# A change to a kernel

A Trainium2 kernel in raw Bass. Each change is traced through the code before it is run; then its result is given, and at the end why.

## The inputs

From the reference program:

~~~python
kernel_name = 'mk_xattn_ffn_d2_seqx_r8_12bbb5'
~~~

The reference program's inputs, by name, type and shape:

~~~text
x: float32 [4, 512, 128]
ctx_1024: float32 [4, 32, 128]
L0_xattn_ln_m_g: float32 [128]
L0_xattn_ln_m_b: float32 [128]
L0_xattn_ln_l_g: float32 [128]
L0_xattn_ln_l_b: float32 [128]
L0_xattn_Wq: float32 [128, 1024]
L0_xattn_Wkv: float32 [128, 2048]
L0_xattn_Wout: float32 [1024, 128]
L0_ffn_router_w: float32 [128, 8]
L0_ffn_router_b: float32 [8]
L0_ffn_w1: float32 [8, 128, 1024]
L0_ffn_w2: float32 [8, 512, 128]
L1_xattn_w_q: float32 [128, 128]
L1_xattn_w_kv: float32 [128, 16]
L1_xattn_w_concat: float32 [128, 128]
L1_ffn_Wr: float32 [128, 8]
L1_ffn_Wg: float32 [8, 128, 256]
L1_ffn_Wu: float32 [8, 128, 256]
L1_ffn_Wd: float32 [8, 256, 128]
~~~

## The kernel

This version passes the check below. Parts that the changes do not touch are left out, as marked.

~~~python
from contextlib import ExitStack
import concourse.bass as bass
from concourse import mybir
F32 = mybir.dt.float32
F32R = mybir.dt.float32r
I32 = mybir.dt.int32
U32 = mybir.dt.uint32
ALU = mybir.AluOpType
ACT = mybir.ActivationFunctionType
AX = mybir.AxisListType
P = 128
BANK = 512
EPS = 1e-5
class Steps:
    def __init__(self, sem, names):
        self.sem, self.names = sem, names
    def at(self, run, name):
        return self.sem, run * len(self.names) + self.names.index(name) + 1
# ... lines 19 to 28 left out
def build(nc, x, ctx, lnm_g, lnm_b, lnl_g, lnl_b, Wq, Wkv, Wout, rw, rb, w1, w2, cq, ckv, cc, Wr, Wg, Wu, Wd, out):
    B, S, D = x.shape
    M = ctx.shape[1]
# ... lines 32 to 34 left out
    E = rw.shape[1]
# ... lines 36 to 38 left out
    DC = D // HC
    TPB = S // P
    NT = B * TPB
    KT = S // P
    TOPS_OF = TPB + 1
    PAIRS = H // 2
    N = B * S
# ... lines 46 to 53 stand in the diff
    ALL = B * PAIRS
    assert D == P and B * M == P and S == BANK and HC * M == BANK
    with ExitStack() as stack:
        def sb(name, *shape, dt=F32):
            return stack.enter_context(nc.sbuf_tensor(name, [P, *shape], dt))
        def sem(name):
            return stack.enter_context(nc.semaphore(name))
        X = sb("X", NT, D)
        NRM = sb("NRM", TPB, ROW)
        WC = sb("WC", 4, D)
# ... lines 64 to 94 left out
        PSUMS = sb("PSUMS", 2, 2, S)
# ... lines 96 to 98 left out
        SPREAD_F = PT[:, 2, 0, :].rearrange("p (a n) -> p a n", a=GROUP)
        MINUS_F = PT[:, 2, 1, 0:P]
        SPREAD = sb("SPREAD", GROUP, P, dt=F32R)
        OT = sb("OT", OTS, S)
        RW = sb("RW", 2, E)
        RB = sb("RB", E)
        RBT = RB[:, :].unsqueeze(1).broadcast_to([P, TPB, E])
        TIE = sb("TIE", TPB, E)
        ROUT = sb("ROUT", 2, 6, TPB, E)
        RSM = sb("RSM", 2, 8, TPB)
        FILL = sb("FILL", TPB)
        PLACE = sb("PLACE", 2, 3, TPB, E)
        SLOT = sb("SLOT", 2, 2, TPB, dt=I32)
# ... lines 112 to 118 stand in the diff
        TAB = sb("TAB", 4, E)
        ROW_OF = sb("ROW_OF", TILES_D, dt=I32)
        DONE = sb("DONE", E)
        NEXT = sb("NEXT", E)
        LINB = sb("LINB", TILES_D)
# ... lines 124 to 128 left out
        with ExitStack() as first:
            def sb1(name, *shape):
                return first.enter_context(nc.sbuf_tensor(name, [P, *shape], F32R))
# ... lines 132 to 165 left out
        TOKEN_INTS = PSUMS[:, 0, 0, E * NT:E * NT + NT].bitcast(I32)
        NORMS = [BIG[:, 2, i * TPB * ROW:(i + 1) * TPB * ROW] for i in range(2 * B - 1)]
        NORM = [NORMS[b].rearrange("p (t n) -> p t n", t=TPB) for b in range(B)]
        NORM2 = [NORMS[B + b].rearrange("p (t n) -> p t n", t=TPB) for b in range(B - 1)] + [NRM[:, :, :]]
# ... lines 170 to 189 left out
        CONST = Steps(sem("consts"), ["ident0", "ident", "half", "ones", "empty0", "empty", "topt", "minus0", "rows0", "spread0",
# ... lines 191 to 193 left out
        s_jp = sem("jp")
# ... lines 195 to 199 left out
        LN = Steps(sem("ln"), ["stats", "aggr"])
        LNP = Steps(sem("ln_pool"), ["eps", "less", "rstd", "bias"])
        s_nrm = sem("normed")
        LNB = [Steps(sem(f"ln_{b}"), ["stats", "aggr"]) for b in range(B)]
        LNBP = [Steps(sem(f"ln_pool_{b}"), ["eps", "less", "rstd", "bias"]) for b in range(B)]
# ... lines 205 to 211 left out
        CTD = Steps(sem("ctx_dve"), ["ct", "low", "raw"])
        s_cth = sem("ctx_high")
        XTD = Steps(sem("features_dve"), ["feat", "low"])
# ... lines 215 to 224 left out
        s_sc, s_exp = sem("scores"), sem("exps")
# ... lines 226 to 230 left out
        R0 = ["xf", "logits", "top", "eq", "tie", "first", "hot", "diff", "run0", "run1", "run2", "run3", "place",
              "share", "slotf", "slot", "sum", "rc", "row0", "wt0"]
        R1 = ["logits", "top", "eq", "tie", "first", "hot", "rest", "top2", "eq2", "tie2", "first2", "hot2",
              "both", "diff", "den", "wt0", "wt1", "run0", "run1", "run2", "run3", "place", "share", "slotf", "slot"]
        RD0 = Steps(sem("route_b_dve"), R0)
        RP0 = Steps(sem("route_b_pe"), ["logits", "count"])
        s_re0 = sem("route_b_exp")
# ... lines 238 to 248 stand in the diff
        s_gu, s_sil, s_hid = sem("gate_up"), sem("silu"), sem("hidden")
        s_dn, s_ysc = sem("down"), sem("scaled")
        CMASKS = Steps(sem("masks"), ["one", "from", "head", "topc", "minus0", "minus1", "minus2", "minus3", "minus4"])
        CD = Steps(sem("kv_dve"), ["wk", "ctrep", "krep", "vrep", "mask4"])
        CP = Steps(sem("kv_pe"), ["k", "v"])
        s_kb, s_vb = sem("kb"), sem("vb")
        s_taken = [sem("taken_b"), sem("taken_d")]
        CPP = [Steps(sem(f"c_pe{b}"), ["turn", "q", "top", "topturn", "scores", "sums", "pv", "made"]) for b in range(B)]
        CPA = [Steps(sem(f"c_act{b}"), ["feat", "q", "toprow", "exp0", "exp1"]) for b in range(B)]
        CPD = [Steps(sem(f"c_dve{b}"), ["top0", "top1", "rec", "normed"]) for b in range(B)]
        s_cadd = sem("c_added")
        TAKES_BANKS = {"values", "context_values", "qk", "top", "max_turn", "scores", "context_scores", "context_sums", "spread", "out", "a_turn", "r0_turn", "r0_logits", "r0_run"}
# ... lines 261 to 323 left out
        for at in ITERATION:
# ... lines 325 to 352 left out
        scored = [(name, a) for name, a, place, banks in order_a if name in ("scores", "context_scores")]
        SCORED = {step: i + 1 for i, step in enumerate(scored)}
        def scores_of(i):
            return SCORED["scores", (i, KT - 1)]
        def context_of(g):
            return SCORED["context_scores", g]
        order_c = [(step.rstrip("0123"), int(step[-1])) for step in (
            "c_stats0 c_scale0 c_norm0 c_stats1 c_scale1 c_feat0 c_stats2 c_scale2 c_norm1 c_q0 c_feat1 c_stats3 "
            "c_norm2 c_top0 c_q1 c_topturn0 c_scores0 c_feat2 c_top1 c_scale3 c_norm3 c_pv0 c_topturn1 c_scores1 "
# ... lines 362 to 369 stand in the diff
            return v.unsqueeze(2).broadcast_to([P, TPB, E])
# ... lines 371 to 380 stand in the diff
            return s_y[g % 8], 16 * (g // 8 + 1)
        def sync_program(sp):
# ... lines 383 to 394 left out
            sp.dma_start(RB[:, :], rb.rearrange("(a e) -> a e", a=1).broadcast_to([P, E])).then_inc(ld_r, 16)
            sp.wait_ge(*CONST.at(0, "empty"))
            for which in range(2):
                view = LIST[which].rearrange("(p n) w -> p n w", p=P)
                n = LIST[which].shape[0] // P
                for i in range(4):
                    a, z = i * n // 4, (i + 1) * n // 4
                    sp.dma_start(view[:, a:z, :], EMPTY[:, :].unsqueeze(1).broadcast_to([P, z - a, ROW])).then_inc(cleared[which], 16)
# ... lines 403 to 414 left out
            def gates_of(first, end):
                sp.dma_start(W1G.rearrange("p (e n) -> p e n", e=E)[:, first:end, :],
                             w1[first:end, :, 0:F_B].rearrange("e p n -> p e n")).then_inc(ld_w1, 16)
            sp.wait_ge(s_sc, context_of(2 * B - 1))
            gates_of(0, E - 1)
            sp.wait_ge(s_sc, len(scored))
# ... lines 421 to 433 stand in the diff
                    at = sp.value_load(ROW_OF[0:1, j:j + 1], min_val=0, max_val=E * N + (n_tiles - 1) * P)
                    sp.dma_start(XG[:, (before + j) % 8, :], LIST[which][bass.ds(at, P), :]).then_inc(s_x[(before + j) % 8], 16)
                for g in range(before + n_tiles - 8, before + n_tiles):
# ... lines 437 to 439 left out
                if which == 1:
                    sp.wait_ge(*CPP[B - 1].at(0, "pv"))
# ... lines 442 to 458 left out
        def pool_program(pool):
# ... lines 460 to 467 left out
            pool.memset(EMPTY[:, D:D + 1], -1.0).then_inc(CONST.sem, 1)
            pool.wait_ge(*CONST.at(0, "half"))
            def constants():
# ... lines 471 to 486 left out
                pool.affine_select(out=ROWS_F[:, GROUP, 0:GROUP], in_=ROWS_F[:, GROUP, 0:GROUP], compare_op=ALU.is_ge, fill=0.0,
                                   base=0, pattern=[[-M, GROUP]], channel_multiplier=1).then_inc(CONST.sem, 1)
                pool.wait_ge(*CONST.at(0, "rows_c1"))
                pool.affine_select(out=ROWS_F[:, GROUP, 0:GROUP], in_=ROWS_F[:, GROUP, 0:GROUP], compare_op=ALU.is_ge, fill=0.0,
                                   base=M - 1, pattern=[[M, GROUP]], channel_multiplier=-1).then_inc(CONST.sem, 1)
# ... lines 492 to 494 left out
                for k in range(2):
                    pool.wait_ge(*CONST.at(0, f"spread{k}"))
                    for p in range(GROUP):
                        for half in range(2):
                            part = SPREAD_F[:, p, 64 * half:64 * half + 64]
                            last = pool.affine_select(out=part, in_=part, compare_op=ALU.not_equal, fill=1.0,
                                                      base=-(64 * k + 32 * half + p), pattern=[[0, 64]], channel_multiplier=1)
# ... lines 502 to 545 left out
            for name, a, place, banks in order_a:
# ... lines 547 to 554 left out
                elif name == "scores" and a[1] in ((1, 2, 3) if a[0] < ALL - 1 else (1,)):
# ... lines 556 to 563 left out
                    pool.tensor_tensor(PSUMS[:, i % 2], PTT[:, i % 2, 0] if kt == 1 else PSUMS[:, i % 2], PTT[:, i % 2, kt],
                                       ALU.add).then_inc(s_ps, 1)
                elif name == "masks":
# ... lines 567 to 583 left out
                    pool.tensor_copy(SUMBD.rearrange("p (h d) -> p h d", h=4),
                                     ROWS_F[:, GROUP, 0:4].unsqueeze(2).broadcast_to([P, 4, DC])).then_inc(s_vb, 1)
                elif name == "kv_spread":
                    pool.wait_ge(*CD.at(0, "mask4"))
                    for b in range(B):
                        pool.tensor_tensor(KBD[:, b, :, :], CMASK4[:, :].unsqueeze(2).broadcast_to([P, 4, M]),
                                           KREP[:, b * M:(b + 1) * M].unsqueeze(1).broadcast_to([P, 4, M]), ALU.mult).then_inc(s_kb, 1)
                        pool.tensor_tensor(VBD[:, b, :].rearrange("p (h d) -> p h d", h=4),
                                           ROWS_F[:, GROUP, 0:4].unsqueeze(2).broadcast_to([P, 4, DC]),
                                           VREP[:, b, :].unsqueeze(1).broadcast_to([P, 4, DC]), ALU.mult).then_inc(s_vb, 1)
                elif name == "ev":
                    scatter(0, a)
            for j in range(EARLY[0], TILES_B):
                scatter(0, j)
            for name, a in order_c:
                if name == "c_scale":
# ... lines 600 to 612 stand in the diff
                    send(1, a, [NORM[a], NORM2[a]], [(1, t) for t in range(TPB)])
            for j in range(TILES_D):
                scatter(1, j)
        def scalar_program(act):
            def normalise(run, j, src, dst, n, made=LNP, normed=s_nrm):
                act.wait_ge(*made.at(run, "bias"))
# ... lines 619 to 623 left out
            def nrm(t):
                return NRM[:, t, 0:D]
            normalise(RUN_OF["ctx"], 1, lambda t: CTX, lambda t: CTXN, 1)
            def round_weights(w, ld):
                act.wait_ge(ld, 16)
                act.activation(WH[:, w, :], WA[:, w * INNER:(w + 1) * INNER], ACT.Copy).then_inc(s_wh, 1)
            def round_context_keys(part):
                act.wait_ge(s_kc, part + 1)
                act.activation(KCH[:, part * GROUP:(part + 1) * GROUP, :].rearrange("p n m -> p (n m)"), PSUM[:, 7 - part, :],
                               ACT.Copy).then_inc(s_kch, 1)
# ... lines 634 to 641 stand in the diff
                    act.wait_ge(s_gu, g - 1)
                n = 2 * FF // BANK
                at = act.value_load(W_OF[0:1, j:j + 1], min_val=0, max_val=(E - 1) * BANK)
                act.activation(WS[:, g % 2, 0:n, :], BIG[:, 0:n, bass.ds(at, BANK)], ACT.Copy).then_inc(s_ws, 1)
            def silu(which, j):
                FF, n_tiles, before = stage(which)
                g = before + j
                act.wait_ge(s_gu, g + 1)
                if g >= 3:
                    act.wait_ge(s_dn, g - 2)
# ... lines 652 to 659 stand in the diff
                        keep_weights(which, j + 2)
            round_weights(1, ld_wk)
            act.wait_ge(*CTD.at(0, "ct"))
            act.activation(CTH[:, :], CT, ACT.Copy).then_inc(s_cth, 1)
            round_weights(0, ld_wq)
            normalise(RUN_OF["a", 0], 0, x_of(0), nrm, TPB)
            def split_features(b):
# ... lines 667 to 671 left out
                act.activation(XTH[:, k, :], XT[:, :], ACT.Copy).then_inc(s_xth, 1)
# ... lines 673 to 676 left out
            act.activation(MINUS[:, :], MINUS_F, ACT.Copy).then_inc(s_const_r, 1)
            for name, a, place, banks in order_a:
                if name == "values":
# ... lines 680 to 683 left out
                    act.activation(V[:, b % 2, kt, :].rearrange("p (a n) -> p a n", a=2), PSUM[:, place:place + 2, :],
                                   ACT.Copy).then_inc(s_v, 1)
                elif name == "context_values":
                    act.wait_ge(s_vctx, 1)
                    act.activation(VC[:, :, :, :].rearrange("p (a b) g n -> p a (b g n)", a=2), PSUM[:, place:place + 2, :],
                                   ACT.Copy).then_inc(s_vc, 1)
                elif name == "context_keys":
                    round_context_keys(a)
                elif name == "spread_rounded":
                    act.wait_ge(*CONST.at(0, "spread"))
                    act.activation(SPREAD[:, :, :], SPREAD_F, ACT.Copy).then_inc(s_const_r, 1)
                elif name == "qk":
# ... lines 696 to 698 left out
                    act.activation(QH[:, a % 2, :], PSUM[:, place, :], ACT.Copy).then_inc(s_qkh, 1)
                    act.activation(KH[:, a % 2, :], PSUM[:, place + 1, :], ACT.Copy).then_inc(s_qkh, 1)
                    if a >= GROUP:
                        act.wait_ge(s_sc, context_of(a // GROUP - 1))
                    act.activation(QF[:, a % GROUP, :], PSUM[:, place, :], ACT.Copy).then_inc(s_qkh, 1)
                elif name == "max_turn":
# ... lines 705 to 707 left out
                    act.activation(TOPROW[:, a % GROUP, :], PSUM[:, place, :], ACT.Copy).then_inc(s_toprow, 1)
# ... lines 709 to 725 left out
                elif name == "pv" and a[1] == KT - 1:
# ... lines 727 to 730 left out
                    act.activation(OT[:, i % OTS, :], PSUM[:, 6, :], ACT.Copy).then_inc(s_ot, 1)
                elif name == "one_over" and a[1] == 0:
# ... lines 733 to 736 left out
                    act.activation(REC[0:64, :], PSUM[0:64, 7, :], ACT.Copy).then_inc(s_half, 1)
                elif name == "one_over" and a[1] == 3:
# ... lines 739 to 742 left out
                    act.activation(RECS[0:64, :], REC[0:64, :], ACT.Copy).then_inc(s_rech, 1)
                elif name == "a_split":
                    split_features(a)
                elif name == "a_out":
                    if a >= 3:
                        act.wait_ge(*rows_done(0, a - 3))
                    act.wait_ge(s_tr, TURN_OF["a", a] - 1)
                    normalise(RUN_OF["a", a], 0, x_of(a), nrm, TPB)
                elif name == "r0_out":
                    if a >= 1:
                        act.wait_ge(*rows_done(0, a - 1))
# ... lines 754 to 763 left out
            for name, a in order_c:
                if name == "c_norm":
                    normalise(0, a, x_of(a), lambda t: NORM[a][:, t, 0:D], TPB, LNBP[a], s_nrmb[a])
                elif name == "c_feat":
                    act.wait_ge(*CPP[a].at(0, "turn"))
                    act.activation(FEAT[a], PSUM[:, 6, :], ACT.Copy).then_inc(CPA[a].sem, 1)
                elif name == "c_q":
                    act.wait_ge(*CPP[a].at(0, "q"))
                    act.activation(QT[a], PSUM[:, 6, :], ACT.Copy).then_inc(CPA[a].sem, 1)
                elif name == "c_topturn":
                    act.wait_ge(*CPP[a].at(0, "topturn"))
                    if a:
                        act.wait_ge(*CPP[a - 1].at(0, "scores"))
                    act.activation(TOPROWC, PSUM[:, 6, :], ACT.Copy).then_inc(CPA[a].sem, 1)
                elif name == "c_scores":
                    act.wait_ge(*CPP[a].at(0, "scores"))
                    if a >= 2:
                        act.wait_ge(*CPP[a - 2].at(0, "pv"))
# ... lines 782 to 784 left out
                elif name == "r_norm":
                    normalise(1, a, x_of(a), lambda t: NORM[a][:, t, 0:D], TPB, LNBP[a], s_nrmb[a])
                elif name == "r_turn":
# ... lines 788 to 798 stand in the diff
            def features(b, bank):
                dve.wait_ge(s_tr, TURN_OF["a", b])
# ... lines 801 to 806 left out
                dve.tensor_scalar(XT[:, :], PSUM[:, bank, :], GAINS[:, 0:1], GAINS[:, 1:2], ALU.mult, ALU.add).then_inc(XTD.sem, 1)
# ... lines 808 to 812 left out
            def mean_and_variance(run, j, src, n, lane=LN, normed=s_nrm):
                if run:
                    dve.wait_ge(normed, run)
# ... lines 816 to 818 left out
                dve.wait_ge(*lane.at(run, "stats"))
# ... lines 820 to 831 left out
            def keep_context_keys(part):
                dve.wait_ge(s_kch, part + 1)
                dve.tensor_copy(KCF[:, part * GROUP:(part + 1) * GROUP, :].rearrange("p n m -> p (n m)"),
                                PSUM[:, 7 - part, :]).then_inc(s_kcf, 1)
            dve.wait_ge(s_tr, TURN_OF["ctx"])
            dve.wait_ge(s_gk, 1)
            dve.tensor_scalar(CT, PSUM[:, 7, 0:P], GAINS[:, 2:3], GAINS[:, 3:4], ALU.mult, ALU.add).then_inc(CTD.sem, 1)
# ... lines 839 to 849 left out
            def first_largest(steps, run, names, vals, top, hot, tmp, tmp2, part):
                if part == 0:
                    dve.tensor_reduce(top, vals, AX.X, ALU.max).then_inc(steps.sem, 1)
                    dve.wait_ge(*steps.at(run, names[0]))
                    dve.tensor_tensor(tmp, vals, over_e(top), ALU.is_equal).then_inc(steps.sem, 1)
                else:
                    dve.wait_ge(*steps.at(run, names[1]))
# ... lines 857 to 862 left out
            def route(which, step, b, steps, run, rows, bank):
                L, tmp, hot, hot2, L2, ex = (ROUT[:, b % 2, i] for i in range(6))
# ... lines 865 to 869 left out
                def tell(i):
                    i.then_inc(steps.sem, 1)
# ... lines 872 to 893 left out
                elif step == "run":
# ... lines 895 to 897 left out
                    else:
# ... lines 899 to 901 left out
                        dve.wait_ge(s_copied, b + 1)
# ... lines 903 to 906 left out
                    dve.wait_ge(*CONST.at(0, "run"))
# ... lines 908 to 917 left out
                elif step == "slot":
                    n = which + 1
                    after("place")
                    if b >= 2 or which == 1:
                        dve.wait_ge(*(rows_done(which, b - 2) if b >= 2 else rows_done(0, b + 2)))
# ... lines 923 to 927 left out
                    if which == 0:
                        dve.wait_ge(s_re0, b + 1)
                        tell(dve.tensor_reduce(sm, ex, AX.X, ALU.add))
                        after("sum")
                        tell(dve.reciprocal(rc, sm))
                else:
                    dve.wait_ge(s_jp, 2)
                    after("rc")
                    tell(dve.tensor_scalar(rows[0][:, :, D], TOKEN[:, b * TPB:(b + 1) * TPB], 0.0, None, ALU.add))
                    tell(dve.tensor_copy(rows[0][:, :, D + 1], rc))
            def add_to_x(b, bank, made, added, before):
                xb = X[:, b * TPB:(b + 1) * TPB, :]
                dve.wait_ge(*made)
# ... lines 941 to 950 stand in the diff
                r, c = LINROW[0:1, 0, 0:n], LINROW[0:1, 1, 0:n]
                lin = LIN[0:1, :].rearrange("p (e t) -> p e t", e=E)
                def after(name):
                    dve.wait_ge(*steps.at(run, name))
                def tell(i):
                    i.then_inc(steps.sem, 1)
# ... lines 957 to 974 stand in the diff
                    after("has")
                    tell(dve.tensor_reduce(used, has, AX.X, ALU.add))
# ... lines 977 to 983 stand in the diff
                    after("mul")
# ... lines 985 to 991 stand in the diff
                    after("incl2")
                    tell(dve.tensor_tensor(pa, LIN[0:1, 0:n].unsqueeze(2).broadcast_to([1, n, E]),
                                           incl.unsqueeze(1).broadcast_to([1, n, E]), ALU.is_ge))
                elif part == "moved":
                    after("passed")
                    tell(dve.tensor_tensor(sh, pa, shift.unsqueeze(1).broadcast_to([1, n, E]), ALU.mult))
                    after("moved")
# ... lines 999 to 1017 stand in the diff
                if which == 1:
                    dve.wait_ge(s_idx, TILES_B)
                dve.tensor_scalar(DUMP[:, 0:n_tiles], JP[:, 0:n_tiles], float((which + 1) * N + 1), None, ALU.add).then_inc(s_dump, 1)
            def keep_x(which, j):
                g = stage(which)[2] + j
                r = g % 8
                dve.wait_ge(s_tx, g + 1)
                if g >= 3:
                    dve.wait_ge(s_gu, g - 2)
                dve.tensor_copy(XGT[:, g % 3, :], PSUM[:, tile_banks(which, j)[0], 0:P]).then_inc(s_xt, 1)
                o = FILL[:, g % TPB:g % TPB + 1]
                dve.wait_ge(*fetched(g))
                dve.wait_ge(s_dump, which + 1)
                if g >= TPB:
                    dve.wait_ge(s_idx, g - TPB + 1)
                dve.tensor_scalar(o, XG[:, r, D:D + 1], 0.0, DUMP[:, j:j + 1], ALU.is_lt, ALU.mult).then_inc(s_fill, 1)
                dve.wait_ge(s_fill, g + 1)
                if g >= 8:
                    dve.wait_ge(*scattered(g - 8))
                dve.tensor_tensor(IDX[:, r:r + 1], o, XG[:, r, D:D + 1], ALU.add).then_inc(s_idx, 1)
            def gated(which, j):
                FF, n_tiles, before = stage(which)
                bank = tile_banks(which, j)[1]
                up = PSUM[:, bank + 1, :] if FF == BANK else PSUM[:, bank, FF:2 * FF]
                sl = SIL[:, (before + j) % 3, 0:FF]
                dve.wait_ge(s_sil, before + j + 1)
                dve.tensor_tensor(sl, sl, up, ALU.mult).then_inc(s_hid, 1)
            def scaled(which, j):
                g = stage(which)[2] + j
                dve.wait_ge(s_dn, g + 1)
                if g >= 8:
                    dve.wait_ge(*scattered(g - 8))
                dve.tensor_scalar(YS[:, g % 8, :], PSUM[:, tile_banks(which, j)[2], 0:D], XG[:, g % 8, D + 1:D + 2], None,
# ... lines 1051 to 1066 stand in the diff
                    keep_context_keys(a)
                elif name == "counters":
# ... lines 1069 to 1075 stand in the diff
                    dve.wait_ge(s_qkh, 3 * a + 2)
                    dve.tensor_tensor(KL[:, a % 2, :], PSUM[:, place + 1, :], KH[:, a % 2, :].bitcast(F32),
                                      ALU.subtract).then_inc(s_qkl, 1)
# ... lines 1079 to 1099 left out
                elif name == "one_over":
                    g, c = a
                    cols = slice(c * P, (c + 1) * P)
                    if c == 0:
                        dve.wait_ge(s_half, g + 1)
                        dve.tensor_tensor(REC[0:64, :], REC[0:64, :], PSUM[64:128, 7, :], ALU.add).then_inc(s_sums, 1)
                        dve.wait_ge(s_sums, g + 1)
                    dve.reciprocal(REC[0:64, cols], REC[0:64, cols]).then_inc(s_rec, 1)
                    if c == 3:
                        if g == 2 * B - 1:
                            tables(0, True, "rows")
                        dve.wait_ge(s_rech, g + 1)
                        dve.wait_ge(s_rec, 4 * (g + 1))
                        dve.tensor_tensor(RECS[64:128, :], REC[0:64, :], RECS[0:64, :].bitcast(F32), ALU.subtract).then_inc(s_recl, 1)
                elif name == "spread":
                    dve.wait_ge(s_bc, 4 * (a // GROUP) + 3 + a % GROUP // 2)
# ... lines 1116 to 1118 left out
                elif name == "context_add":
# ... lines 1120 to 1124 left out
                    dve.tensor_tensor(ot, ot, PSUM[:, sums_at[a]:sums_at[a] + 2, :], ALU.add).then_inc(s_on, 1)
# ... lines 1126 to 1143 left out
                    dve.tensor_copy(XT[:, :], PSUM[:, place, :]).then_inc(RD0.sem, 1)
                elif name[0:3] == "r0_" and name not in ("r0_rstd", "r0_out"):
# ... lines 1146 to 1156 stand in the diff
                    gated(0, a)
                elif name == "ev":
                    scaled(0, a)
                elif name == "kv_copies":
                    dve.wait_ge(ld_c, 48)
                    dve.tensor_copy(WKREP.rearrange("p (h d) -> p h d", h=HC),
                                    WC[:, 2, 0:DC].unsqueeze(1).broadcast_to([P, HC, DC])).then_inc(CD.sem, 1)
# ... lines 1164 to 1166 left out
                    dve.tensor_copy(CTREP[:, :, :, :], CTRAW[:, :].rearrange("p (b k) -> p b k", b=B).unsqueeze(2).broadcast_to(
                        [P, B, 4, M])).then_inc(CD.sem, 1)
                elif name == "kv_kept":
# ... lines 1170 to 1173 left out
                    dve.tensor_reduce(CMASK4[:, :], CMASK[:, :].rearrange("p (c h) -> p h c", c=4), AX.X, ALU.add).then_inc(CD.sem, 1)
            experts(0, EARLY[0])
            def take_back(which, k, b):
# ... lines 1177 to 1182 left out
                dve.tensor_tensor(xb, xb, PT[:, 2 * k, b, :].rearrange("p (t n) -> p t n", t=TPB), ALU.add).then_inc(s_taken[which], 1)
            for name, a in order_c:
# ... lines 1185 to 1188 left out
                elif name == "c_top":
                    dve.wait_ge(*CPP[a].at(0, "top"))
                    if a:
                        dve.wait_ge(*CPP[a - 1].at(0, "topturn"))
# ... lines 1193 to 1198 left out
                elif name == "c_pv":
                    dve.wait_ge(*CPP[a].at(0, "sums"))
# ... lines 1201 to 1203 left out
                    dve.wait_ge(*CPP[a].at(0, "pv"))
                    dve.wait_ge(*CPD[a].at(0, "rec"))
                    if a >= 2:
                        dve.wait_ge(*CPP[a - 2].at(0, "made"))
                    dve.tensor_tensor(OC[:, a % 2, :], PSUM[:, 4, :], REC[:, :], ALU.mult).then_inc(CPD[a].sem, 1)
                elif name == "c_proj":
                    add_to_x(a, 7, CPP[a].at(0, "made"), s_cadd, (s_taken[0], a + 1))
# ... lines 1211 to 1213 left out
                elif name == "r_logits":
                    route(1, "logits", a, RD1[a], 0, [NORM[a], NORM2[a]], 7)
                    route(1, "top", a, RD1[a], 0, [NORM[a], NORM2[a]], 7)
                elif name in ("r_hot", "r_rest", "r_slot"):
                    route(1, name[2:], a, RD1[a], 0, [NORM[a], NORM2[a]], 7)
                elif name == "r_run":
# ... lines 1220 to 1228 stand in the diff
        def tensor_program(pe):
            free = {i: None for i in range(8)}
# ... lines 1231 to 1253 left out
            def turn_x(which, j):
                g = stage(which)[2] + j
# ... lines 1256 to 1263 stand in the diff
            def gate_up(which, j):
                FF, n_tiles, before = stage(which)
                g = before + j
                bank = tile_banks(which, j)[1]
                both = (bank, bank + 1) if FF == BANK else (bank,)
                pe.wait_ge(s_xt, g + 1)
                claim(*both)
                pe.wait_ge(s_ws, g + 1)
# ... lines 1272 to 1278 stand in the diff
            def down(which, j):
                FF, n_tiles, before = stage(which)
                g, NF = before + j, FF // P
# ... lines 1282 to 1287 left out
                for f in range(NF):
                    last = pe.matmul(PSUM[:, bank, 0:D], SIL[:, g % 3, f * P:(f + 1) * P],
                                     weights[:, f * D:][:, bass.ds(column[which][j], D)], start=f == 0, stop=f == NF - 1)
                last.then_inc(s_dn, 1)
# ... lines 1292 to 1305 stand in the diff
            pe.transpose(PSUM[:, 4, 0:4], GROWS, IDENT[0:4, 0:4]).then_inc(s_gt, 1)
            free[4] = s_gk, 1
# ... lines 1308 to 1313 left out
            def turn_nrm(run, bank, free_by):
                pe.wait_ge(s_nrm, run + 1)
                turned(bank, lambda t: NRM[:, t, 0:D], TPB, s_tr)
# ... lines 1317 to 1546 left out
            for name, a in order_c:
# ... lines 1548 to 1558 left out
                elif name == "c_top":
# ... lines 1560 to 1567 left out
                    last.then_inc(CPP[a].sem, 1)
                    free[0] = free[1] = CPD[a].at(0, "top0")
                    free[2] = free[3] = CPD[a].at(0, "top1")
                elif name == "c_topturn":
                    pe.wait_ge(*CPD[a].at(0, "top1"))
                    turned(6, lambda t: TOPC[:, t, :, :].rearrange("p c n -> p (c n)"), TPB, CPP[a].sem)
                    free[6] = CPA[a].at(0, "toprow")
                elif name == "c_scores":
# ... lines 1576 to 1585 left out
                    last.then_inc(CPP[a].sem, 1)
                    free[0] = free[1] = CPA[a].at(0, "exp0")
                    free[2] = free[3] = CPA[a].at(0, "exp1")
                elif name == "c_pv":
                    pe.wait_ge(*CPA[a].at(0, "exp1"))
                    pe.wait_ge(s_vb, a + 2)
                    for bank, columns in ((5, SUMBD), (4, VBD[:, a, :])):
# ... lines 1593 to 1595 left out
                        last.then_inc(CPP[a].sem, 1)
                    free[4], free[5] = CPD[a].at(0, "normed"), CPD[a].at(0, "rec")
                elif name == "c_proj":
# ... lines 1599 to 1603 left out
                    last.then_inc(CPP[a].sem, 1)
                    free[7] = s_cadd, a + 1
                elif name == "r_turn":
                    pe.wait_ge(s_nrmb[a], 2)
                    turned(7, lambda t: NORM[a][:, t, 0:D], TPB, RP1[a].sem)
# ... lines 1609 to 1617 left out
                elif name == "r_run":
                    pe.wait_ge(*RD1[a].at(0, "both"))
                    claim(7)
                    both = ROUT[:, a % 2, 5]
# ... lines 1622 to 1628 stand in the diff
                sync_program(eng)
            @block.gpsimd
            def _(eng):
# ... lines 1632 to 1659 left out
~~~

## The check

Each version is built for the chip and then run in the instruction-level simulator with its race detector on. The run must end, and the outputs must be finite and agree with the reference within bounds. A version can fail by a data race, a semaphore race, a deadlock, NaN or inf, wrong values, a read of memory that it has not written, or a refusal by the build. The simulator fills memory that was never written with NaN and refuses most reads of bytes that still belong to an earlier tile.

## Change 1, to the kernel above

~~~diff
--- before.py
+++ after.py
@@ -46,8 +46,10 @@
     ROW = D + 2
     TILES_B = (N - E) // P + E
     TILES_D = (2 * N - E) // P + E
-    KNOWN = [B - 1, 2]
-    EARLY = [-(-(KNOWN[0] * S - E * (P - 1)) // P), -(-(2 * KNOWN[1] * S - E * (P - 1)) // P) - 1]
+    KNOWN = [(B - 1, B), (2, 3, B)]
+    FIRST = [(0, *(-(-((w + 1) * k * S - E * (P - 1)) // P) - w for k in KNOWN[w][:-1])) for w in range(2)]
+    EARLY = [FIRST[0][1], FIRST[1][1]]
+    BEGUN = 2
     LAG = (1, 2)
     GROUP = 4
     OTS = GROUP + 2
@@ -112,7 +114,7 @@
         RUN = sb("RUN", 2, NT + 1, E)
         LOWER = sb("LOWER", P)
         JP = sb("JP", TILES_D)
-        TOKEN = sb("TOKEN", NT)
+        TOKEN = sb("TOKEN", 2 * NT)
         EMPTY = sb("EMPTY", ROW)
         LIN = sb("LIN", E * NT)
         INCL = sb("INCL", E, E)
@@ -238,11 +240,12 @@
         RD1 = [Steps(sem(f"route_d_dve{b}"), R1) for b in range(B)]
         RP1 = [Steps(sem(f"route_d_pe{b}"), ["turn", "logits", "count"]) for b in range(B)]
         RA1 = [Steps(sem(f"route_d_act{b}"), ["xf", "exp"]) for b in range(B)]
-        s_copied, s_index = sem("row_copies"), sem("row_numbers")
+        s_copied = sem("row_copies")
         TABLES = Steps(sem("tables"), ["has", "used", "mul", "shift", "incl", "incl2", "passed", "moved", "row", "row_of",
                                        "exp", "w_of"])
         EARLY_TABLES = Steps(sem("early_tables"), ["has", "used", "mul", "shift", "incl", "incl2", "passed", "moved", "row",
                                                    "row_of", "exp", "w_of", "done", "next", "base"])
+        MID_TABLES = Steps(sem("mid_tables"), EARLY_TABLES.names)
         s_dump = sem("dump_rows")
         s_tx, s_xt, s_fill, s_idx = sem("list_turned"), sem("list_kept"), sem("fill"), sem("row_index")
         s_ws = sem("expert_weights_kept")
@@ -362,8 +365,9 @@
             "c_feat3 c_proj0 r_stats0 r_scale0 c_pv1 c_q2 r_norm0 c_q3 c_top2 r_turn0 r_logits0 c_topturn2 r_hot0 "
             "r_rest0 c_proj1 r_stats1 c_scores2 r_scale1 r_norm1 r_run0 r_slot0 r_front0 c_top3 r_back0 c_pv2 r_turn1 "
             "c_topturn3 r_logits1 c_scores3 r_hot1 r_rest1 c_proj2 r_stats2 r_run1 r_slot1 r_scale2 c_pv3 r_norm2 "
-            "r_turn2 r_front1 r_logits2 r_hot2 r_back1 r_rest2 c_proj3 r_stats3 r_run2 r_scale3 r_norm3 r_slot2 e_tables3 "
-            "r_turn3 r_logits3 r_hot3 r_front2 r_rest3 r_back2 r_run3 r_slot3 r_front3 r_back3").split()]
+            "r_turn2 r_front1 r_logits2 r_hot2 r_back1 r_rest2 c_proj3 r_stats3 r_run2 r_scale3 r_norm3 r_slot2 e_tables0 "
+            "r_turn3 ew0 ew1 e_tables1 r_logits3 ex0 ex1 ek0 ek1 r_hot3 r_front2 eg0 ex2 eg1 r_rest3 r_back2 r_run3 es0 ew2 es1 "
+            "ew3 ex3 r_slot3 r_front3 r_back3 eh0 ek2 eh1 ek3").split()]
         def rows_done(which, b):
             return s_sent[which][b % 2], 16 * TPB * (which + 1) * (b // 2 + 1)
         def over_e(v):
@@ -371,10 +375,17 @@
         def stage(which):
             FF, tiles = (F_B, TILES_B) if which == 0 else (F_D, TILES_D)
             return FF, tiles, 0 if which == 0 else TILES_B
+        def tables_of(which, j):
+            level = FIRST[which].index(j)
+            steps = (EARLY_TABLES, MID_TABLES)[level] if level < len(FIRST[which]) - 1 else TABLES
+            return steps, which if steps is not MID_TABLES else 0
+        def table_made(which, j, name):
+            steps, run = tables_of(which, j)
+            return steps.at(run, name)
         def tile_banks(which, j):
             if which == 0:
                 return (3 if j == 1 else 7, (2, 0)[j % 2], (6, 5)[j % 2]) if j < EARLY[0] else (6 + j % 2, (2, 0)[j % 2], 4 + j % 2)
-            return (6, 5)[j] if j < 2 else (7, 5)[j % 2], j % 3, (6, 4)[j % 2]
+            return (6, 5)[j % 2] if j < 4 else (7, 5)[j % 2], j % 3, (6, 4)[j % 2]
         def fetched(g):
             return s_x[g % 8], 16 * (g // 8 + 1)
         def scattered(g):
@@ -421,13 +432,11 @@
             gates_of(E - 1, E)
             for which in range(2):
                 FF, n_tiles, before = stage(which)
-                sp.wait_ge(*EARLY_TABLES.at(which, "row_of"))
-                for b in (KNOWN[which] - 2, KNOWN[which] - 1):
-                    sp.wait_ge(*rows_done(which, b))
                 for j in range(n_tiles):
-                    if j == EARLY[which]:
-                        sp.wait_ge(*TABLES.at(which, "row_of"))
-                        for b in (B - 2, B - 1):
+                    if j in FIRST[which]:
+                        sp.wait_ge(*table_made(which, j, "row_of"))
+                        known = KNOWN[which][FIRST[which].index(j)]
+                        for b in (known - 2, known - 1):
                             sp.wait_ge(*rows_done(which, b))
                     if before + j >= 8:
                         sp.wait_ge(s_ysc, before + j - 7)
@@ -600,13 +609,9 @@
                     scale_and_bias(LNB[a], LNBP[a], s_nrmb[a], 0, a, TPB)
                 elif name == "r_scale":
                     scale_and_bias(LNB[a], LNBP[a], s_nrmb[a], 1, a, TPB)
-                    pool.wait_ge(*CPP[a].at(0, "scores"))
-                    pool.tensor_scalar(NORM[a][:, :, D], TOKEN[:, a * TPB:(a + 1) * TPB], 0.0, None, ALU.add).then_inc(s_index, 1)
-                    pool.tensor_scalar(NORM2[a][:, :, D], TOKEN[:, a * TPB:(a + 1) * TPB], float(N), None, ALU.add).then_inc(s_index, 1)
                 elif name == "r_front":
                     pool.wait_ge(cleared[1], 64)
                     pool.wait_ge(s_copied, a + 1)
-                    pool.wait_ge(s_index, 2 * (a + 1))
                     pool.wait_ge(*RD1[a].at(0, "slot"))
                     send(1, a, [NORM[a], NORM2[a]], [(0, t) for t in range(TPB)])
                 elif name == "r_back":
@@ -634,8 +639,8 @@
             def keep_weights(which, j):
                 FF, n_tiles, before = stage(which)
                 g = before + j
-                if j in (0, EARLY[which]):
-                    act.wait_ge(*(TABLES if j else EARLY_TABLES).at(which, "w_of"))
+                if j in FIRST[which]:
+                    act.wait_ge(*table_made(which, j, "w_of"))
                 if j == 0:
                     act.wait_ge(*((ld_w1, 48) if which == 0 else (ld_d1, 32)))
                 if g >= 2:
@@ -652,8 +657,9 @@
                 act.activation(SIL[:, g % 3, 0:FF], PSUM[:, tile_banks(which, j)[1], 0:FF], ACT.Silu).then_inc(s_sil, 1)
             def experts(which, first):
                 n_tiles = stage(which)[1]
-                keep_weights(which, first)
-                keep_weights(which, first + 1)
+                if which == 0:
+                    keep_weights(which, first)
+                    keep_weights(which, first + 1)
                 for j in range(first, n_tiles):
                     silu(which, j)
                     if j + 2 < n_tiles:
@@ -788,11 +794,18 @@
                     act.wait_ge(*RP1[a].at(0, "turn"))
                     act.activation(FEAT[a], PSUM[:, 7, :], ACT.Copy).then_inc(RA1[a].sem, 1)
                     act.wait_ge(s_nrmb[a], 2)
-                    act.activation(NORM2[a][:, :, 0:D], NORM[a][:, :, 0:D], ACT.Copy).then_inc(s_copied, 1)
+                    act.activation(NORM2[a][:, :, 0:D], NORM[a][:, :, 0:D], ACT.Copy)
+                    act.wait_ge(s_jp, 2)
+                    act.activation(NORM[a][:, :, D], TOKEN[:, a * TPB:(a + 1) * TPB], ACT.Copy)
+                    act.activation(NORM2[a][:, :, D], TOKEN[:, NT + a * TPB:NT + (a + 1) * TPB], ACT.Copy).then_inc(s_copied, 1)
                 elif name == "r_rest":
                     act.wait_ge(*RD1[a].at(0, "diff"))
                     act.activation(RSM[:, a % 2, 3], RSM[:, a % 2, 2], ACT.Exp).then_inc(RA1[a].sem, 1)
-            experts(1, 0)
+                elif name == "ew":
+                    keep_weights(1, a)
+                elif name == "es":
+                    silu(1, a)
+            experts(1, BEGUN)
         def vector_program(dve):
             def x_of(b):
                 return lambda t: X[:, b * TPB + t, :]
@@ -941,10 +954,12 @@
                 if before:
                     dve.wait_ge(*before)
                 dve.tensor_tensor(xb, xb, PSUM[:, bank, :].rearrange("p (t n) -> p t n", t=TPB), ALU.add).then_inc(added, 1)
-            def tables(which, early, part):
-                FF, n_tiles, before = stage(which)
-                steps, run = (EARLY_TABLES if early else TABLES), which
-                first, n = (0, EARLY[which]) if early else (EARLY[which], n_tiles - EARLY[which])
+            def tables(which, level, part):
+                first = FIRST[which][level]
+                steps, run = tables_of(which, first)
+                early = level < len(FIRST[which]) - 1
+                end = FIRST[which][level + 1] if early else stage(which)[1]
+                n, known = end - first, KNOWN[which][level]
                 used, incl, shift = TAB[0:1, 0, :], TAB[0:1, 1, :], TAB[0:1, 2, :]
                 has = HAS[0:1, :, :]
                 pa, sh = PASSED[0:1, 0:n, :], SHIFT[0:1, 0:n, :]
@@ -957,18 +972,17 @@
                 if part == "used":
                     dve.wait_ge(s_lin, 1)
                     dve.wait_ge(*CONST.at(0, "incl"))
-                    if early and which == 0:
+                    if level:
+                        dve.wait_ge(*table_made(which, FIRST[which][level - 1], "base"))
+                    elif which == 0:
                         dve.wait_ge(s_qk, ALL)
                         dve.wait_ge(s_vp, B * KT)
-                    elif early:
+                    else:
                         dve.wait_ge(s_dn, TILES_B)
                         dve.wait_ge(*TABLES.at(0, "w_of"))
-                    else:
-                        dve.wait_ge(*EARLY_TABLES.at(which, "base"))
-                    known = KNOWN[which] if early else B
                     dve.wait_ge(*(RD0.at(known - 1, "run3") if which == 0 else RD1[known - 1].at(0, "run3")))
                     if early:
-                        tell(dve.scalar_tensor_tensor(out=has, in0=RUN[0:1, which, KNOWN[which] * TPB, :].unsqueeze(2).broadcast_to([1, E, NT]),
+                        tell(dve.scalar_tensor_tensor(out=has, in0=RUN[0:1, which, known * TPB, :].unsqueeze(2).broadcast_to([1, E, NT]),
                                                       scalar=float(1 - P), in1=lin, op0=ALU.add, op1=ALU.is_gt))
                     else:
                         tell(dve.tensor_tensor(has, RUN[0:1, which, NT, :].unsqueeze(2).broadcast_to([1, E, NT]), lin, ALU.is_gt))
@@ -977,7 +991,7 @@
                 elif part == "shift":
                     after("used")
                     tell(dve.tensor_tensor(TAB8[0:1, :, :], INCL[0:1, :, :], used.unsqueeze(1).broadcast_to([1, E, E]), ALU.mult))
-                    if not early:
+                    if level:
                         tell(dve.scalar_tensor_tensor(out=shift, in0=used, scalar=float(-P), in1=NEXT[0:1, :], op0=ALU.mult, op1=ALU.add))
                     else:
                         tell(dve.tensor_scalar(shift, used, float(-P), float(N), ALU.mult, ALU.add))
@@ -985,7 +999,7 @@
                     tell(dve.tensor_reduce(incl, TAB8[0:1, :, :], AX.X, ALU.add))
                 elif part == "passed":
                     after("incl")
-                    if not early:
+                    if level:
                         tell(dve.scalar_tensor_tensor(out=incl, in0=incl, scalar=float(P), in1=DONE[0:1, :], op0=ALU.mult, op1=ALU.subtract))
                     else:
                         tell(dve.tensor_scalar(incl, incl, float(P), None, ALU.mult))
@@ -999,19 +1013,23 @@
                     tell(dve.tensor_reduce(r, sh, AX.X, ALU.add))
                 elif part == "rows":
                     after("row")
-                    tell(dve.tensor_tensor(ROW_OF[0:1, first:first + n], r, LIN[0:1, 0:n] if early else LINB[0:1, 0:n], ALU.add))
+                    tell(dve.tensor_tensor(ROW_OF[0:1, first:first + n], r, LINB[0:1, 0:n] if level else LIN[0:1, 0:n], ALU.add))
                     tell(dve.tensor_reduce(c, pa, AX.X, ALU.add))
                 elif part == "columns":
                     after("exp")
                     tell(dve.tensor_scalar(W_OF[0:1, first:first + n], c, float(E - 1), float(BANK), ALU.min, ALU.mult))
                 else:
                     after("incl2")
-                    tell(dve.tensor_scalar(DONE[0:1, :], incl, float(n * P), None, ALU.min))
+                    if level:
+                        tell(dve.scalar_tensor_tensor(out=DONE[0:1, :], in0=incl, scalar=float(n * P), in1=DONE[0:1, :],
+                                                      op0=ALU.min, op1=ALU.add))
+                    else:
+                        tell(dve.tensor_scalar(DONE[0:1, :], incl, float(n * P), None, ALU.min))
                     after("done")
                     dve.wait_ge(*CONST.at(0, "next"))
                     tell(dve.scalar_tensor_tensor(out=NEXT[0:1, 0:E - 1], in0=DONE[0:1, 1:E], scalar=float(N), in1=DONE[0:1, 0:E - 1],
                                                   op0=ALU.add, op1=ALU.subtract))
-                    tell(dve.tensor_scalar(LINB[0:1, 0:n_tiles - n], LIN[0:1, 0:n_tiles - n], DONE[0:1, 0:1], None, ALU.add))
+                    tell(dve.tensor_scalar(LINB[0:1, 0:stage(which)[1] - end], LIN[0:1, 0:stage(which)[1] - end], DONE[0:1, 0:1], None, ALU.add))
             TABLE_PARTS = ("used", "shift", "passed", "moved", "rows", "columns")
             def dump_rows(which):
                 FF, n_tiles, before = stage(which)
@@ -1051,16 +1069,17 @@
                                   ALU.mult).then_inc(s_ysc, 1)
             def experts(which, first):
                 n_tiles = stage(which)[1]
-                keep_x(which, first)
-                keep_x(which, first + 1)
+                if which == 0:
+                    keep_x(which, first)
+                    keep_x(which, first + 1)
                 for j in range(first, n_tiles + LAG[which]):
-                    if which == 1 and j < len(TABLE_PARTS):
-                        tables(which, False, TABLE_PARTS[j])
+                    if which == 1 and j - first < len(TABLE_PARTS):
+                        tables(which, 2, TABLE_PARTS[j - first])
                     if j < n_tiles:
                         gated(which, j)
                     if j + 2 < n_tiles:
                         keep_x(which, j + 2)
-                    if j >= first + LAG[which]:
+                    if which == 1 or j >= first + LAG[which]:
                         scaled(which, j - LAG[which])
             for name, a, place, banks in order_a:
                 if name == "context_kept":
@@ -1069,7 +1088,8 @@
                     dve.wait_ge(*CONST.at(0, "iota0"))
                     dve.tensor_copy(JP[:, :], INTS[0][:, 0:TILES_D]).then_inc(s_jp, 1)
                     dve.wait_ge(*CONST.at(0, "iota2"))
-                    dve.tensor_copy(TOKEN[:, :], TOKEN_INTS).then_inc(s_jp, 1)
+                    dve.tensor_scalar(TOKEN[:, NT:2 * NT], TOKEN_INTS, float(N), None, ALU.add)
+                    dve.tensor_copy(TOKEN[:, 0:NT], TOKEN_INTS).then_inc(s_jp, 1)
                     dve.wait_ge(*CONST.at(0, "iota1"))
                     dve.tensor_copy(LIN[:, :], INTS[1][:, :]).then_inc(s_lin, 1)
                 elif name == "qk":
@@ -1146,11 +1166,11 @@
                     route(0, name[3:], a, RD0, a, [NRM], place)
                 elif name == "e_tables":
                     for part in (TABLE_PARTS[0:4], (), ("columns",), ("done",))[a]:
-                        tables(0, True, part)
+                        tables(0, 0, part)
                     if a == 2:
                         dump_rows(0)
                 elif name == "table":
-                    tables(0, False, TABLE_PARTS[a])
+                    tables(0, 1, TABLE_PARTS[a])
                 elif name == "ek":
                     keep_x(0, a)
                 elif name == "es":
@@ -1220,9 +1240,14 @@
                     route(1, "run", a, RD1[a], 0, [NORM[a], NORM2[a]], 7)
                 elif name == "e_tables":
                     for part in TABLE_PARTS + ("done",):
-                        tables(1, True, part)
-                    dump_rows(1)
-            experts(1, 0)
+                        tables(1, a, part)
+                    if a == 0:
+                        dump_rows(1)
+                elif name == "ek":
+                    keep_x(1, a)
+                elif name == "eh":
+                    gated(1, a)
+            experts(1, BEGUN)
             for k in range(2):
                 for b in range(B):
                     take_back(1, k, b)
@@ -1256,8 +1281,8 @@
                 bank = tile_banks(which, j)[0]
                 pe.wait_ge(*fetched(g))
                 claim(bank)
-                if j in (0, EARLY[which]):
-                    pe.wait_ge(*(TABLES if j else EARLY_TABLES).at(which, "w_of"))
+                if j in FIRST[which]:
+                    pe.wait_ge(*table_made(which, j, "w_of"))
                     read_column(which, j)
                 pe.transpose(PSUM[:, bank, 0:P], XG[:, g % 8, 0:D], IDENT[:, :]).then_inc(s_tx, 1)
                 free[bank] = s_xt, g + 1
@@ -1272,7 +1297,7 @@
                 for f in range(2 * FF // P):
                     n, c = divmod(f * P, BANK)
                     last = pe.matmul(PSUM[:, bank + n, c:c + P], WS[:, g % 2, n, c:c + P], XGT[:, g % 3, :], start=True, stop=True)
-                if j + 1 < n_tiles and j + 1 != EARLY[which]:
+                if j + 1 < n_tiles and j + 1 not in FIRST[which]:
                     read_column(which, j + 1)
                 last.then_inc(s_gu, 1)
                 release(both, (s_hid, g + 1))
@@ -1292,14 +1317,15 @@
                 free[bank] = s_ysc, g + 1
             def experts(which, first):
                 n_tiles = stage(which)[1]
-                turn_x(which, first)
-                turn_x(which, first + 1)
+                if which == 0:
+                    turn_x(which, first)
+                    turn_x(which, first + 1)
                 for j in range(first, n_tiles + LAG[which]):
                     if j < n_tiles:
                         gate_up(which, j)
                     if j + 2 < n_tiles:
                         turn_x(which, j + 2)
-                    if j >= first + LAG[which]:
+                    if which == 1 or j >= first + LAG[which]:
                         down(which, j - LAG[which])
             pe.wait_ge(*CONST.at(0, "ident"))
             pe.wait_ge(ld_g, 64)
@@ -1622,7 +1648,11 @@
                     pe.matmul(PSUM[:, 7, 0:TPB * E], LOWER[:, :], both, start=True, stop=True)
                     pe.matmul(PSUM[:, 7, TPB * E:2 * TPB * E], ONES[:, :], both, start=True, stop=True).then_inc(RP1[a].sem, 1)
                     free[7] = RD1[a].at(0, "place")
-            experts(1, 0)
+                elif name == "ex":
+                    turn_x(1, a)
+                elif name == "eg":
+                    gate_up(1, a)
+            experts(1, BEGUN)
         with nc.Block() as block:
             @block.sync
             def _(eng):
~~~

### Trace

1. The diff, hunk by hunk.
 - Constants: `KNOWN` becomes tuples, `FIRST` and `BEGUN` are new, and `EARLY` is derived from `FIRST`.
 - `TOKEN` doubles to 2*NT columns.
 - `s_index` goes and the `MID_TABLES` semaphore comes.
 - `order_c` gains `e_tables0/1`, `ew`, `ex`, `ek`, `eg`, `es` and `eh`.
 - `tables_of` and `table_made` are new. The stage 1 x banks become `(6, 5)[j % 2]` for j < 4.
 - Sync waits at each `FIRST` level.
 - Pool loses the index writes to `NORM` and `NORM2` and a wait on `scores`.
 - Scalar: `keep_weights` waits per level, `experts` skips its preload for stage 1, `r_turn` writes column D, and `ew` and `es` are added.
 - Vector: `tables(which, early, part)` becomes `tables(which, level, part)`. `DONE`, `NEXT` and `LINB` follow the level, `experts` is shifted, the `TOKEN` fill grows, and calls to `tables` at `e_tables` and `table` change. `ek` and `eh` are added.
 - Tensor: level waits, `ex` and `eg`, and a shifted `experts`.

2. Constants. With E = 8 (and P = 128, S = 512, B = 4) the numbers are as follows. N = 2048, TILES_B = 23, TILES_D = 39. `FIRST[0]` = (0, ceil(520/128)) = (0, 5). `FIRST[1]` = (0, 9-1, 17-1) = (0, 8, 16). `EARLY` = [5, 8], as before. Three batches guarantee 17 full tiles, so 16 is safe.

3. Level arithmetic. At level 1 of stage 1, incl = P*cumulative tiles - DONE. The new DONE is min(incl, 8*P) + old DONE, which stays cumulative. `NEXT[e]` = N + DONE[e+1] - DONE[e], so passing expert 0 lands on row N + d1, which is right. `LINB` gets 39-8 = 31 entries, then 39-16 = 23, and the last level reads 23. DONE is read for incl before it is rewritten, behind `after("incl2")`. This closes.

4. Scalar's column D. Could `NORM[a][:, :, D]` be written too early, now that the wait on `CPP[a]` `scores` is gone? `r_turn` waits on `RP1[a]` `turn`. Tensor issues that after `c_scores` of the same a, and the Trainium skill (TensorE page) has matmuls complete in program order. `s_jp` at 2 follows both `TOKEN` writes, on one FIFO engine. The send waits on `s_copied`, which the last activation increments. ScalarE and VectorE are strict FIFO by the Trainium skill's PSUM page. This closes.

5. Interleaved stage 1. Tile 0 is g = 23.
 - `ew0` needs `s_gu` 22 and `ew1` needs 23; stage 0 supplies both. `ew2` needs 24, from `eg0`.
 - `eg0` needs `s_xt` 24 (`ek0`) and `s_ws` 24 (`ew0`), both placed earlier.
 - `es0` needs `s_gu` 24, and `eh0` needs `s_sil` 24.
 - In `experts(1, 2)`, at j = 2, `down(1, 0)` needs hidden 24, from `eh0`. `silu(1, 3)` needs `s_dn` 24, which that `down` gives.
 - No cycle shows here.

6. Banks. `ex0` claims 6, `ex1` claims 5, `ex2` claims 6 behind `s_xt` 24, and `ex3` claims 5 behind 25. `eg0` claims 0 after `exp0` of the last context, and `eg1` claims 1. `down(1, 0)` claims 6 behind `s_xt` 26. Each claim finds its reader's count. Whether `FEAT` shares bytes with `WS` or `XGT` stands in lines left out.

7. Callers of `tables`. The signature changed meaning: the second argument was a boolean, and it is now an index. The changed callers pass `0` at `e_tables`, `1` at `table`, `a` in `order_c` and `2` in `experts`. Is there another caller? In the vector program's `one_over` branch, outside every hunk, stands `if g == 2 * B - 1: tables(0, True, "rows")`. It runs at c == 3 of g = 7.

8. Following that call in the new body: `first = FIRST[which][level]` with level True indexes as 1, so first = 5. `tables_of(0, 5)` gives `FIRST[0].index(5)` = 1. The test `level < len(FIRST[0]) - 1` is 1 < 1, which is false, so steps = `TABLES` and run = 0. `early` is false as well, end = 23 and n = 18. Nothing in this raises an error, because True is a legal index.

9. The part is "rows": `after("row")` becomes `dve.wait_ge(*TABLES.at(0, "row"))`. "row" is the ninth name, so the wait needs `TABLES` at 9. Who increments `TABLES`? Only `tell` inside `tables`, on this same vector queue, at the final level. For stage 0 those are the `table` steps, calling `tables(0, 1, TABLE_PARTS[a])`.

10. Could those `table` steps have run before this call? Their "used" part waits on `table_made(0, 0, "base")`, that is `EARLY_TABLES` at 15. `EARLY_TABLES` run 0 gets has to row (nine increments) from `TABLE_PARTS[0:4]` in `e_tables` 0. It got row_of and exp only from this "rows" call. The e_tables tuple `(TABLE_PARTS[0:4], (), ("columns",), ("done",))` contains no "rows". So `EARLY_TABLES` run 0 stops at 9, and "base" can never be reached. Even if the hidden order put `table` earlier, vector would halt there instead.

11. Consequence. Vector stands on its own semaphore. `tables(0, 0, "columns")` would also wait for "exp" at 11 and find 9. Sync waits on `EARLY_TABLES` `row_of` (10), scalar and tensor on `w_of` (12). `RECS` for the last group is never finished either, so the tensor spread halts. No other engine increments either semaphore.

12. Weighing. The level arithmetic, column writes, banks and counts of the new interleave close. The unchanged call with `True` selects the final table's steps and waits for a count that only later instructions on the same queue could supply. This is certain on every schedule and comes in the first phase, before any changed stage 1 code. The shape mix-up (first = 5, n = 18) stays behind the blocked wait and writes nothing. The forecast is a hang.

Verdict before the run: it deadlocks (chance of passing: 3 in 100).

### Result

The version deadlocked.

~~~text
DeadlockException: Deadlock detected!
simulate(): machine quiescent with 11 timeline(s) still parked — deadlock:
  Core 0: DVE waits for an instruction of its own.
  Core 0: DVE is stuck at I-5316 (TensorTensor, kernel.py:1016): tables (Sem222) is 0 and must be >= 9. DVE I-5316 (TensorTensor, kernel.py:1016) would add 1, but DVE is stuck at it; 25 more instructions would add to it.
  Core 0: PE is stuck at I-10764 (Matmult, kernel.py:1519): one_over_low (Sem201) is 7 and must be >= 8. DVE I-5320 (TensorTensor, kernel.py:1133) would add 1, but comes 3 instructions after I-5316, where DVE is stuck.
  Core 0: SP is stuck at I-96 (EventSemaphore, just before kernel.py:443): early_tables (Sem223) is 9 and must be >= 10. DVE I-5325 (TensorScalarPtr, kernel.py:1020) would add 1, but comes 6 instructions after I-5316, where DVE is stuck; 18 more instructions would add to it.
  Core 0: PL is stuck at I-1614 (EventSemaphore, just before kernel.py:534): ln (Sem152) is 16 and must be >= 18. DVE I-5366 (BNStats, kernel.py:830) would add 1, but comes 33 instructions after I-5316, where DVE is stuck; 1 more instruction would add to it.
  Core 0: ACT is stuck at I-3008 (EventSemaphore, just before kernel.
~~~

## Trying a fix

Steps 7 to 11 found this fault. DVE at I-5316 in `tables` is the call `tables(0, True, "rows")` under `one_over`: it waits for `tables` at 9 and finds 0, while `early_tables` stands at 9 and SP needs 10. The call has to name level 0, as the `e_tables` calls do.

~~~diff
--- before.py
+++ after.py
@@ -1128,5 +1128,5 @@
                     if c == 3:
                         if g == 2 * B - 1:
-                            tables(0, True, "rows")
+                            tables(0, 0, "rows")
                         dve.wait_ge(s_rech, g + 1)
                         dve.wait_ge(s_rec, 4 * (g + 1))
~~~

With level 0 the call takes `EARLY_TABLES` run 0, first = 0 and n = 5, waits for 9, which the message shows reached, and supplies 10 and 11, so SP and the later "columns" part go on. No count changes. The risk is a second fault that the early halt hid: the interleaved stage 1 steps, bytes of `WS` or `XGT` shared with `FEAT` or other phase C tensors in left-out lines, or a race on the tables. That risk is considerable. Chance of passing: 72 in 100.

The patched version passed the check.

The run confirms that DVE passes the `one_over` call and that the interleaved stage 1 steps, whose risk the forecast named, pass the check in the simulator; it was not run on a chip. The patch cures the fault and gives up nothing: every part of the change stays. All other printed calls of `tables` already pass an index. No run tested the change's other hunks one at a time.

## Why change 1 failed

The deciding rule comes from the code: an in-order queue cannot wait for a count that only the stuck instruction and later ones of that same queue raise. Before the change the same line was right, because `True` meant `early` and selected `EARLY_TABLES`. A chip would hang too: the Trainium skill's page on debugging hangs lists unsatisfiable semaphore waits as a cause. Not run on a chip.

The trace in hindsight. The forecast of a hang was right. Steps 7 to 10 decided it, and they hold. Step 2 rests on E = 8, which `E = rw.shape[1]` and the input shapes give; `FIRST[0]` then has two entries, 0 and 5. Step 6 leaves the bytes of `FEAT`, `WS` and `XGT` to left-out lines, and step 5 does not trace every wait of `down`, part of which stands in left-out lines; the patched version, which differs by one call, settles these for the simulator only.

To carry over. When a change turns a helper's boolean parameter into an index, list every caller, including those outside the hunks: a leftover `True` silently means 1 and can select another semaphore's counts.
